# Routing stage: tokens laid out consecutively per partition (residual load and store, output projection, token numbers)

A Trainium2 kernel in raw Bass, reviewed for correctness before it was run.

## The reference

~~~python
import numpy as np
import jax
import jax.numpy as jnp
def _softmax(x, axis=-1):
    return jax.nn.softmax(x, axis=axis)
def _gelu(x):
    return jax.nn.gelu(x, approximate=True)
def _silu(x):
    return jax.nn.silu(x)
def _sigmoid(x):
    return jax.nn.sigmoid(x)
def _layernorm(x, axis=-1, eps=1e-05):
    m = jnp.mean(x, axis=axis, keepdims=True)
    v = jnp.var(x, axis=axis, keepdims=True)
    return (x - m) / jnp.sqrt(v + eps)
def _scatter_add(tgt, idx, src, axis=0):
    return tgt.at[idx].add(src)
def _segment_sum(src, seg, n):
    return jax.ops.segment_sum(src, seg, n)
kernel_name = 'mk_early_fusion_d1_tok_img1024_r4_a8685e'
def setup_inputs(seed: int=0):
    np.random.seed(seed)
    _w = jnp.asarray
    def _rec_inputs():
        import jax
        import jax.numpy as jnp
        _rk = jax.random.key(seed)
        x = -0.00150118 + 0.499729 * jax.random.normal(jax.random.fold_in(_rk, 1), (8, 256, 64, 2), jnp.float32)
        txt = 0.00326275 + 2.8086 * jax.random.normal(jax.random.fold_in(_rk, 2), (8, 512, 256), jnp.float32)
        return (x, txt)
    x, txt = _rec_inputs()
    def _L0_tok_setup():
        import jax, jax.numpy as jnp
        import numpy as np
        import math
        H = 256
        N = 64
        CH = 1
        SEQ_L = 256
        key = jax.random.key(seed)
        k1, k2, k3, k4 = jax.random.split(key, 4)
        log_dt = jax.random.uniform(k1, (H,), dtype=jnp.float32, minval=math.log(0.001), maxval=math.log(0.1))
        inv_A_real = jnp.log(0.5 * jnp.ones((H, N), jnp.float32)) + 0.1 * jax.random.normal(k2, (H, N), dtype=jnp.float32)
        A_imag = jnp.broadcast_to(math.pi * jnp.arange(N, dtype=jnp.float32), (H, N)).copy()
        B_ri = jax.random.normal(k3, (H, N, 2), dtype=jnp.float32) * 0.5
        C_ri = jax.random.normal(k4, (CH, H, N, 2), dtype=jnp.float32) * 0.5
        return {'log_dt': log_dt, 'inv_A_real': inv_A_real, 'A_imag': A_imag, 'B_ri': B_ri, 'C_ri': C_ri, 'L': SEQ_L}
    _L0_tok_all = _L0_tok_setup()
    _L0_tok_in = {k: v for k, v in _L0_tok_all.items() if k in ('log_dt', 'inv_A_real', 'A_imag', 'B_ri')}
    del _L0_tok_all
    def _L0_attn_setup():
        import jax, jax.numpy as jnp
        import numpy as np
        H, KV, DH = (16, 4, 64)
        def _rotate_half(t):
            t1, t2 = (t[..., :DH // 2], t[..., DH // 2:])
            return jnp.concatenate([-t2, t1], axis=-1)
        key = jax.random.key(seed)
        k1, k2, k3, k4, k5 = jax.random.split(key, 5)
        B, L, D = (1, 1024, 256)
        s = 0.02
        return {'x': jax.random.normal(k1, (B, L, D), dtype=jnp.float32), 'Wq': jax.random.normal(k2, (D, H * DH), dtype=jnp.float32) * s, 'Wk': jax.random.normal(k3, (D, KV * DH), dtype=jnp.float32) * s, 'Wv': jax.random.normal(k4, (D, KV * DH), dtype=jnp.float32) * s, 'Wo': jax.random.normal(k5, (H * DH, D), dtype=jnp.float32) * s}
    _L0_attn_all = _L0_attn_setup()
    _L0_attn_in = {k: v for k, v in _L0_attn_all.items() if k in ('Wq', 'Wk', 'Wv', 'Wo')}
    del _L0_attn_all
    def _L0_ffn_setup():
        import jax, jax.numpy as jnp
        import numpy as np
        HIDDEN = 256
        NUM_EXPERTS = 8
        TOP_K = 2
        B, S = (4, 256)
        key = jax.random.key(seed)
        ks = jax.random.split(key, 8)
        H, E = (HIDDEN, NUM_EXPERTS)
        sc = lambda fan_in: 1.0 / np.sqrt(fan_in)
        x = jax.random.normal(ks[0], (B, S, H), dtype=jnp.float32)
        Wr = jax.random.uniform(ks[1], (H, E), minval=-sc(H), maxval=sc(H), dtype=jnp.float32)
        br = jax.random.uniform(ks[2], (E,), minval=-sc(H), maxval=sc(H), dtype=jnp.float32)
        W1 = jax.random.uniform(ks[3], (E, H, 2 * H), minval=-sc(H), maxval=sc(H), dtype=jnp.float32)
        b1 = jax.random.uniform(ks[4], (E, 2 * H), minval=-sc(H), maxval=sc(H), dtype=jnp.float32)
        W2 = jax.random.uniform(ks[5], (E, 2 * H, H), minval=-sc(2 * H), maxval=sc(2 * H), dtype=jnp.float32)
        b2 = jax.random.uniform(ks[6], (E, H), minval=-sc(2 * H), maxval=sc(2 * H), dtype=jnp.float32)
        return {'x': x, 'Wr': Wr, 'br': br, 'W1': W1, 'b1': b1, 'W2': W2, 'b2': b2}
    _L0_ffn_all = _L0_ffn_setup()
    _L0_ffn_in = {k: v for k, v in _L0_ffn_all.items() if k in ('Wr', 'br', 'W1', 'b1', 'W2', 'b2')}
    del _L0_ffn_all
    return {'x': x, 'txt': txt, 'L0_tok_log_dt': _L0_tok_in['log_dt'], 'L0_tok_inv_A_real': _L0_tok_in['inv_A_real'], 'L0_tok_A_imag': _L0_tok_in['A_imag'], 'L0_tok_B_ri': _L0_tok_in['B_ri'], 'L0_attn_Wq': _L0_attn_in['Wq'], 'L0_attn_Wk': _L0_attn_in['Wk'], 'L0_attn_Wv': _L0_attn_in['Wv'], 'L0_attn_Wo': _L0_attn_in['Wo'], 'L0_ffn_Wr': _L0_ffn_in['Wr'], 'L0_ffn_br': _L0_ffn_in['br'], 'L0_ffn_W1': _L0_ffn_in['W1'], 'L0_ffn_b1': _L0_ffn_in['b1'], 'L0_ffn_W2': _L0_ffn_in['W2'], 'L0_ffn_b2': _L0_ffn_in['b2']}
def reference(x, txt, L0_tok_log_dt, L0_tok_inv_A_real, L0_tok_A_imag, L0_tok_B_ri, L0_attn_Wq, L0_attn_Wk, L0_attn_Wv, L0_attn_Wo, L0_ffn_Wr, L0_ffn_br, L0_ffn_W1, L0_ffn_b1, L0_ffn_W2, L0_ffn_b2):
    import jax
    import jax.numpy as jnp
    def _L0_tok_ref(log_dt, inv_A_real, A_imag, B_ri, C_ri, L):
        import jax, jax.numpy as jnp
        import numpy as np
        import math
        H = 256
        N = 64
        CH = 1
        SEQ_L = 256
        dt = jnp.exp(log_dt)
        A = -jnp.exp(inv_A_real) + 1j * A_imag
        B = B_ri[..., 0] + 1j * B_ri[..., 1]
        C = C_ri[..., 0] + 1j * C_ri[..., 1]
        dtA = A * dt[:, None]
        dA = (1.0 + dtA / 2) / (1.0 - dtA / 2)
        C_term = C * B[None]
        log_dA = jnp.log(dA)
        V = jnp.exp(log_dA[:, :, None] * jnp.arange(L))
        K = 2.0 * jnp.einsum('chn,hnl->chl', C_term, V).real
        return K.astype(jnp.float32)
    def _L0_attn_ref(x, Wq, Wk, Wv, Wo):
        import jax, jax.numpy as jnp
        import numpy as np
        H, KV, DH = (16, 4, 64)
        def _rotate_half(t):
            t1, t2 = (t[..., :DH // 2], t[..., DH // 2:])
            return jnp.concatenate([-t2, t1], axis=-1)
        B, L, D = x.shape
        G = H // KV
        q = (x @ Wq).reshape(B, L, H, DH)
        k = (x @ Wk).reshape(B, L, KV, DH)
        v = (x @ Wv).reshape(B, L, KV, DH)
        inv_freq = 1.0 / 10000.0 ** (jnp.arange(0, DH, 2, dtype=jnp.float32) / DH)
        t = jnp.arange(L, dtype=jnp.float32)
        freqs = t[:, None] * inv_freq[None, :]
        emb = jnp.concatenate([freqs, freqs], axis=-1)[None, :, None, :]
        cos, sin = (jnp.cos(emb), jnp.sin(emb))
        q = q * cos + _rotate_half(q) * sin
        k = k * cos + _rotate_half(k) * sin
        qg = q.reshape(B, L, KV, G, DH)
        scale = DH ** (-0.5)
        attn = jnp.einsum('bqkgd,bskd->bkgqs', qg, k) * scale
        attn = jax.nn.softmax(attn, axis=-1)
        out = jnp.einsum('bkgqs,bskd->bqkgd', attn, v).reshape(B, L, H * DH)
        return out @ Wo
    def _L0_ffn_ref(x, Wr, br, W1, b1, W2, b2):
        import jax, jax.numpy as jnp
        import numpy as np
        HIDDEN = 256
        NUM_EXPERTS = 8
        TOP_K = 2
        B, S = (4, 256)
        B_, S_, H = x.shape
        xf = x.reshape(-1, H)
        logits = xf @ Wr + br
        topk_w, topk_idx = jax.lax.top_k(logits, TOP_K)
        topk_w = jax.nn.softmax(topk_w, axis=-1)
        gate = jnp.sum(jax.nn.one_hot(topk_idx, NUM_EXPERTS, dtype=xf.dtype) * topk_w[..., None], axis=1)
        h = jax.nn.relu(jnp.einsum('th,ehf->etf', xf, W1) + b1[:, None, :])
        y = jnp.einsum('etf,efh->eth', h, W2) + b2[:, None, :]
        out = jnp.einsum('te,eth->th', gate, y)
        return out.reshape(B_, S_, H)
    h = _L0_tok_ref(L0_tok_log_dt, L0_tok_inv_A_real, L0_tok_A_imag, L0_tok_B_ri, x, 256)
    h = jnp.concatenate([h, txt], axis=1)
    h = h + _L0_attn_ref(_layernorm(h, axis=-1), L0_attn_Wq, L0_attn_Wk, L0_attn_Wv, L0_attn_Wo)
    h = h + _L0_ffn_ref(_layernorm(h, axis=-1), L0_ffn_Wr, L0_ffn_br, L0_ffn_W1, L0_ffn_b1, L0_ffn_W2, L0_ffn_b2)
    return h
_drawn_inputs = setup_inputs
def setup_inputs(seed=0):
    import zlib
    import numpy as np
    out = dict(_drawn_inputs(seed))
    spreads = {}
    factors = {'L0_tok_inv_A_real': 2.679,
     'L0_attn_Wq': 8.0,
     'L0_attn_Wk': 8.0,
     'L0_attn_Wv': 8.0,
     'L0_attn_Wo': 8.0,
     'L0_ffn_br': 27.488,
     'L0_ffn_b1': 58.103,
     'L0_ffn_b2': 30.701,
     'L0_ffn_Wr': 2.799,
     'L0_ffn_W1': 3.988,
     'L0_ffn_W2': 3.003}
    for name, (base, spread) in spreads.items():
        noise = np.random.default_rng([zlib.crc32(name.encode()), seed]).standard_normal(out[name].shape)
        drawn = base * np.exp(spread * noise) if base else spread * noise
        out[name] = jnp.asarray(drawn.astype(out[name].dtype))
    for name, factor in factors.items():
        out[name] = (out[name] * factor).astype(out[name].dtype)
    return out
~~~

## The kernel before

This version passed the check below.

Parts that the change does not touch are left out, as marked.

~~~python
import math
from contextlib import ExitStack
import numpy as np
import concourse.bass as bass
from concourse import mybir
P = 128
NB, SEQ, D = 8, 768, 256
IMG, TXT = 256, 512
NS = 64
HEADS, KV, DH = 16, 4, 64
GH = HEADS // KV
TT = SEQ // P
IT = IMG // P
KC = D // P
TOK = NB * SEQ
NE, FF, TOPK = 8, 512, 2
FC = FF // P
EPS = 1e-5
LOADED = (5 * KC + 2) * 16
NIT = NB * KV
STRIDE = TOK + P
SLOTS = NE * STRIDE
NT = TOK * TOPK // P + NE - 1
AHEAD = 8
DX = D + 8
# ... lines 26 to 29 left out
ALU = mybir.AluOpType
ACT = mybir.ActivationFunctionType
AX = mybir.AxisListType
# ... lines 33 to 35 left out
class Tally:
# ... lines 37 to 42 left out
    def link(self, ins):
        self.eng.wait_ge(self.sem, self.base + self.mark(ins))
def token_rows(img_d, c):
    return img_d[c].rearrange("r d -> (r d)").rearrange("(q x b) -> x q b", x=16, b=64)
def normalise_rows(v, k, x, ln, tiles):
# ... lines 48 to 66 left out
def vandermonde(nc, sem, io, ident, img_d, wq, wk, wv, wr, br, loaded, x0, ln, x_in, text_ready):
    AN, BN = 4, 64
    GM = NB * AN
    HH = IMG // P
    SL = 16
    SQUARE = [8, 16, 32]
    LOG2E, MAGIC = 1.4426950408889634, 12582912.0
    LN2HI, LN2LO = 0.693359375, -2.12194440e-4
    with ExitStack() as ctx:
        def sb(name, shape, dt=F32):
            return ctx.enter_context(nc.sbuf_tensor(name, shape, dt))
# ... lines 78 to 97 left out
        ps = ctx.enter_context(nc.psum_tensor("ps_v", [P, 8, 512], F32))
# ... lines 99 to 105 left out
        with nc.Block() as block:
            @block.sync
            def _(sp):
                sp.dma_start(logdt[:], io["log_dt"].rearrange("(a p) -> p a", p=P), allow_slow_non_contiguous=True).then_inc(loaded_a, 16)
                sp.dma_start(inva[:], io["inv_A_real"].rearrange("(a p) n -> p a n", p=P)).then_inc(loaded_a, 16)
                sp.dma_start(aim[:], io["A_imag"].rearrange("(a p) n -> p a n", p=P)).then_inc(loaded_a, 16)
                sp.dma_start(bri[:], io["B_ri"].rearrange("(a p) n r -> p a n r", p=P)).then_inc(loaded_a, 16)
                for c in range(NB):
                    sp.dma_start(cnat[:, c], io["x"][c].rearrange("(a p) n r -> p a n r", p=P)).then_inc(loaded_c, 16)
                for c in range(KC):
                    rows = slice(P * c, P * c + P)
                    sp.dma_start(wv[:, c], io["Wv"][rows]).then_inc(loaded, 16)
                    for h in range(2):
                        half = slice(DH // 2 * h, DH // 2 * (h + 1))
                        for w, name in ((wk, "Wk"), (wq, "Wq")):
                            sp.dma_start(w[:, c, h].rearrange("p (x d) -> p x d", d=DH // 2),
                                         io[name][rows].rearrange("p (x d) -> p x d", d=DH)[:, :, half]).then_inc(loaded, 16)
                sp.dma_start(wr[:], io["Wr"].rearrange("(k p) n -> p k n", p=P)).then_inc(loaded, 16)
                sp.dma_start(br[:], io["br"].unsqueeze(0).to_broadcast([P, NE])).then_inc(loaded, 16)
                sp.dma_start(x0[:, IT:TT, :], io["txt"][0].rearrange("(t p) d -> p t d", p=P)).then_inc(x_in, 16)
                for q in range(4):
                    sp.wait_ge(bank_out, 2 * (q + 1))
                    for n in (q, q + 4):
                        sp.dma_start(token_rows(img_d, 0)[:, 8 * n:8 * n + 8, :], kt[0:P:NB, 8 * n:8 * n + 8, :]).then_inc(stored, 16)
                sp.wait_ge(stored, 16 * 8)
                sp.wait_ge(loaded, LOADED)
            @block.gpsimd
            def _(pool):
                pool.memset(ident[:], 0.0).then_inc(id_ready, 1)
                pool.wait_ge(id_ready, 1)
                pool.affine_select(out=ident[:], in_=ident[:], compare_op=ALU.not_equal, fill=1.0, base=0,
                                   pattern=[[-1, P]], channel_multiplier=1).then_inc(id_ready, 1)
            @block.scalar
            def _(act):
# ... lines 140 to 182 left out
            def _(v):
# ... lines 184 to 266 left out
                v.wait_ge(x_in, 16)
                normalise_rows(v, Tally(v, text_dve), x0, ln, range(IT, TT)).then_inc(text_ready, 1)
    return kt
def load_rows(eng, oT, oT_d, oT_in, b, q):
    oT_b = oT_d.rearrange("(b g) p h s -> b p g h s", g=KV)[b]
    for half in range(2):
        tok = slice(SEQ // 2 * half, SEQ // 2 * (half + 1))
        for g in range(KV):
            eng.dma_start(oT[:, q, g, :, tok], oT_b[:, g, :, tok]).then_inc(oT_in[2 * q + half], 16)
def attention(nc, sem, io, ident, img_d, oT_d, wq, wk, wv, loaded, kt, wo, oT, wo_in, oT_in, x, ln, x_in, text_ready):
    STEPS = GH * TT
    HALF = SEQ // 2
    QD = 32
    NQ, NJ = P // QD, SEQ // QD
    HALFSTEPS = STEPS // 2
    RING = 4
    HH = DH // 2
    TURN = [(0, 0), (0, 1), (1, 0), (1, 1)]
    Q_JOBS = [("q", c, h) for c, h in TURN]
    K_JOBS = [("k", c, h) for c, h in TURN]
    N_JOBS = [("n", n, 0) for n in range(3)]
    V_JOBS = [("v", n, 0) for n in range(TT // 2)]
    JOBS = [Q_JOBS, Q_JOBS + N_JOBS, Q_JOBS + K_JOBS, Q_JOBS + V_JOBS]
    FIRST = [("text", 0, 0), ("text", 1, 0), ("k", 1, 0), ("k", 1, 1), ("image", 0, 0), ("k", 0, 0), ("k", 0, 1),
             ("q", 1, 0), ("q", 1, 1), ("q", 0, 0), ("q", 0, 1)] + Q_JOBS
    IMAGE_AT = FIRST.index(("image", 0, 0))
    FIRST_AT = {"q1": 11}
    JOB_AT = {0: [], 4: [19, 21, 23, 25], 7: [19, 19, 21, 21, 23, 23, 25], 8: [19, 19, 21, 21, 23, 23, 25, 25]}
    GROUP = 3
    GROUP_AT = {2 * n + 3: n for n in range(NJ // GROUP)}
    O_AT = {18: (0, 1), 19: (2, 3)}
    INV_AT = 7
    STATS_AT = [(KV - 2, 19), (KV - 2, 21), (KV - 2, 23)]
    STATS_1_AT = [(0, 17), (0, 19), (0, 21)]
    LINKS = 6
    NORMS = 2 * TT + 15
    Q_MOVES, K_MOVES, V_MOVES, V_STORES = 4, 4, NQ, NQ
    with ExitStack() as ctx:
        def sb(name, shape, dt=F32):
            return ctx.enter_context(nc.sbuf_tensor(name, shape, dt))
# ... lines 307 to 321 left out
        inv_d = nc.dram_tensor("inv_d", (QD, NQ, QD), F32, kind="Internal").ap()
        q_d = nc.dram_tensor("q_d", (P, 2, SEQ), F32, kind="Internal").ap()
        v_d = nc.dram_tensor("v_d", (2, KV, QD, NQ, TT, DH), F32, kind="Internal").ap()
        S = ctx.enter_context(nc.psum_tensor("ps_s", [P, 2, 2, 512], F32))
        O = ctx.enter_context(nc.psum_tensor("ps_o", [P, NQ, 512], F32))
# ... lines 327 to 431 left out
        with nc.Block() as block:
            @block.sync
            def _(sp):
                def load(b):
                    sp.dma_start(x[:, 0:IT, :], img_d[b].rearrange("(t p) d -> p t d", p=P)).then_inc(x_in, 16)
                    sp.dma_start(x[:, IT:TT, :], io["txt"][b].rearrange("(t p) d -> p t d", p=P)).then_inc(x_in, 16)
                def move_k(par, g):
                    for r in range(2):
# ... lines 440 to 504 left out
                def next_stage():
# ... lines 506 to 511 left out
                    hold(sp, q_in[1], q_loads(NIT - 1))
                    sp.dma_start(wo[:], io["Wo"].rearrange("(k p) n -> p k n", p=P)).then_inc(wo_in, 16)
                    load_rows(sp, oT, oT_d, oT_in, 0, 0)
                def drain():
# ... lines 516 to 518 left out
                    hold(sp, o_stored, NIT * 16)
                sp.dma_start(x[:, 0:IT, :], img_d[0].rearrange("(t p) d -> p t d", p=P)).then_inc(x_in, 16)
                sp.dma_start(table[:], io["rotary"]).then_inc(table_in, 16)
                for c in range(1, NB):
                    sp.dma_start(token_rows(img_d, c), kt[c:P:NB]).then_inc(rows_stored, 16)
                for r in (1, 0):
                    hold(sp, part["k"], (2 - r) * LINKS)
# ... lines 526 to 536 left out
            def _(pe):
                def project(X, job, c, h, xn, g):
# ... lines 539 to 541 left out
                    elif job == "image":
                        for m in range(4):
                            last = pe.transpose(X[:, P * m:P * m + P], x[:, m % IT, P * (m // IT):P * (m // IT) + P], ident[:])
                    elif job == "n":
                        for m in range(4):
                            k, t = (4 * c + m) // TT, (4 * c + m) % TT
                            last = pe.transpose(X[:, P * m:P * m + P], x[:, t, P * k:P * k + P], ident[:])
                    elif job == "v":
                        for t in range(2):
                            tok = slice(P * (2 * c + t), P * (2 * c + t) + P)
                            for k in range(KC):
                                last = pe.matmul(X[:, KV * DH * t:KV * DH * (t + 1)], xn[:, k, tok], wv[:, k, :], start=(k == 0), stop=(k == KC - 1))
                    else:
                        for k in range(KC):
                            w = wq[:, k, h, P * g:P * g + P] if job == "q" else wk[:, k, h, :]
                            last = pe.matmul(X[:, 0:HALF], w, xn[:, k, HALF * c:HALF * c + HALF], start=(k == 0), stop=(k == KC - 1))
                    last.then_inc(x_done, 1)
                def scores(b, g, s):
# ... lines 560 to 567 left out
                    for r in range(2):
                        rows = slice(DH * r, DH * r + DH)
                        last = pe.matmul(S[:, s % 2, r, 0:HALF], qT[rows, par, 2 * hp + c, P * t:P * t + P], kT[rows, par, :], start=True, stop=True)
                    last.then_inc(scores_ready, 1)
                def values(par, j):
                    for c in range(2):
                        for q in range(NQ):
                            rows = slice(QD * q, QD * q + QD)
                            last = pe.matmul(O[DH * c:DH * c + DH, q, 0:HALF], vrep[rows, j % NQ, j // NQ, :], keys(par, c, j, rows),
                                             start=(j == 0), stop=(j == NJ - 1))
# ... lines 578 to 604 left out
                for n, (job, c, h) in enumerate(FIRST):
                    if n == IMAGE_AT:
                        pe.wait_ge(norm_ready, 1)
                    wait(pe, x_out, n if n in (2, IMAGE_AT + 1) else n - NQ + 1)
                    project(O[:, n % NQ], job, c, h, xT, 0 if n < FIRST_AT["q1"] else 1)
                pe.wait_ge(x_out, FIRST_AT["q1"])
                loop(pe, iteration, drain)
            @block.scalar
            def _(act):
                def evacuate(X, n, job, c, h, free):
# ... lines 615 to 617 left out
                    if job == "text":
                        out = act.activation(xT[:, c, IT * P:SEQ], X, ACT.Copy)
                    elif job == "image":
                        out = act.activation(xT[:, :, 0:IT * P], X.rearrange("p (k s) -> p k s", k=KC), ACT.Copy)
                    elif job == "n":
                        out = act.activation(xT[:].rearrange("p c s -> p (c s)")[:, 4 * P * c:4 * P * (c + 1)], X, ACT.Copy)
                    elif job == "v":
                        out = act.activation(vraw[:, :, 2 * c:2 * c + 2, :].rearrange("p g t d -> p t g d"), X.rearrange("p (t g d) -> p t g d", t=2, g=KV), ACT.Copy)
                    elif job == "q":
                        out = act.activation(raw[:, c, h, :], X[:, 0:HALF], ACT.Copy, scale=DH ** -0.5)
                    else:
                        out = act.activation(raw[:, 2 + c, h, :], X[:, 0:HALF], ACT.Copy)
                    out.then_inc(x_out, 1)
# ... lines 631 to 641 left out
                def copies(b, g, s):
                    for bb, gg, n, (job, c, h) in jobs_at(b, g, s):
# ... lines 644 to 646 left out
                        if job == "k" and h == 0:
                            free = part["k"], bb * (2 * LINKS) + (c + 1 if bb else 2) * LINKS
                        if (job, c) == ("v", 0) and i:
                            free = v_stored, bb * (V_STORES * 16) + V_STORES * 16
                        evacuate(O[:, n % NQ], job_no(bb, gg, n), job, c, h, free)
                def iteration(b, g):
                    i = b * KV + g
                    for s in range(STEPS):
# ... lines 655 to 663 left out
                        elif not first_it(i):
                            copies(b if g else b - 1, (g - 1) % KV, STEPS - 1)
                def drain():
                    exps(NIT - 1, 1, STEPS - 1)
                    for q in range(NQ):
                        copy_o(NIT - 1, q)
                for n, (job, c, h) in enumerate(FIRST):
                    free = (part["q"], (2 - c) * LINKS) if n >= FIRST_AT["q1"] and h == 0 else None
                    evacuate(O[:, n % NQ], n, job, c, h, free)
                loop(act, iteration, drain)
            @block.gpsimd
            def _(pool):
# ... lines 676 to 688 left out
                def iteration(b, g):
# ... lines 690 to 692 left out
                    if not last_it(i):
                        for c in range(2):
                            rotate(pool, "q", c, i * 2 + (2 + c), scratch, jobs_before(b, g, 2 * c + 2), [(q_stored, i * 16)] if i else [(q_first[j], 64) for j in range(GH)])
                    if g == KV - 1 and not last_batch(b):
                        for c in range(2):
# ... lines 698 to 704 left out
            def _(v):
# ... lines 706 to 737 left out
                k = Tally(v, norm_dve)
                normalise_rows(v, k, x, ln, range(IT)).then_inc(norm_ready, 1)
                v.nop().then_inc(norm_dve, NORMS - k.n)
                v.memset(inv[:], 1.0).then_inc(set_ready, 1)
# ... lines 742 to 747 left out
def route(nc, block, sb, PS, sem, io, ident, img_d, oT_d, xs_d, acc_d, oT, oT_in, wo_in, h1, run, base, exp_i, src_i, tail_i, needs_i, held_by, adds_i, wo, wr, br, weights, weights_in, table_ready, adds_ready):
# ... lines 749 to 753 left out
    xn = sb("r_xn", [P, 2, TT, DX])
    xT = sb("r_xT", [P, KC, SEQ])
    lg, m8, i8 = sb("r_lg", [P, TT, NE]), sb("r_m8", [P, TT, 8]), sb("r_i8", [P, TT, 8], U32)
    top = sb("r_top", [P, TT, TOPK])
# ... lines 758 to 762 left out
    gr = sb("r_gr", [P, TT])
    tile_no, pairs, pads = sb("r_tile_no", [P, NT]), sb("r_pairs", [P, NT]), sb("r_pads", [P, DX])
    full, needs_dve = sb("r_full", [P, 1]), sem("r_needs_dve")
    tok_i = sb("r_tok_i", [P, NB, TT], I32)
    dl, ex, den = (sb(f"r_g{n}", [P, TT]) for n in range(3))
    A, XT, L = PS[:, 0:3], PS[:, 3:6], PS[:, 6]
    C = PS[:, 7, 0:2 * TT * NE].rearrange("p (r t e) -> p r t e", r=2, t=TT)
    const = sem("r_const")
    h_in = [sem(f"r_h_in{q}") for q in range(2)]
    oT_free, h1_ready, var_ready, sd_ready, xn_ready = (sem(f"r_{n}") for n in ("oT_free", "h1_ready", "var_ready", "sd_ready", "xn_ready"))
    rstd_ready, run_ready, xn_free = sem("r_rstd_ready"), sem("r_run_ready"), sem("r_xn_free")
    tr_done, xT_ready, lg_done = sem("r_tr_done"), sem("r_xT_ready"), sem("r_lg_done")
    mask_ready, count_done, gap_ready, ex_ready, idx_ready = (sem(f"r_{n}") for n in ("mask_ready", "count_done", "gap_ready", "ex_ready", "idx_ready"))
    table_dve, zeroed = sem("r_table_dve"), [sem(f"r_zeroed{q}") for q in range(2)]
    h_stored, tail_ready, placed = sem("r_h_stored"), sem("r_tail_ready"), sem("r_placed")
    norm_dve, pick_dve, place_dve = sem("r_norm_dve"), sem("r_pick_dve"), sem("r_place_dve")
    scattered = [sem(f"r_scattered{q}") for q in range(2)]
    TURN_AT, LOGITS_AT, COUNTS_AT = 1, 2, 3
    NORM, PICK, PLACE = 2 * TT + 4, 2 * TT + 4, TT + 7
    def loop(iteration, drain, eng):
        iteration(0, 0)
        with eng.Fori(0, (NB - 2) // 2) as k:
            iteration(k * 2 + 1, 1)
            iteration(k * 2 + 2, 0)
        iteration(NB - 1, 1)
        drain()
    first = lambda b: isinstance(b, int) and b == 0
    @block.sync
    def _(sp):
        sp.nop().then_inc(oT_free, 3)
        assert NE == NB
        for b in range(NB):
            if b + 1 < NB:
                sp.wait_ge(oT_free, b * TT + 3)
                load_rows(sp, oT, oT_d, oT_in, b + 1, (b + 1) % 2)
            sp.dma_start(b1[:, b], io["b1"][b].rearrange("(c p) -> p c", p=P), allow_slow_non_contiguous=True).then_inc(weights_in, 16)
            sp.dma_start(w2[:, b], io["W2"][b].rearrange("(c p) f -> p c f", p=P)).then_inc(weights_in, 16)
            sp.dma_start(b2[:, b], io["b2"][b].unsqueeze(0).to_broadcast([P, D])).then_inc(weights_in, 16)
        sp.wait_ge(weights_in, 3 * NE * 16)
        sp.wait_ge(tail_ready, 1)
        for x in range(0, NE, 2):
            row = sp.value_load(tail_i[0:1, x:x + 1], min_val=x * STRIDE, max_val=x * STRIDE + TOK)
            sp.dma_start(xs_d[bass.ds(row, P), :], pads[:]).then_inc(zeroed[0], 16)
        sp.wait_ge(table_ready, 1)
    @block.gpsimd
    def _(pool):
        pool.memset(ones[:], 1.0).then_inc(const, 1)
        pool.wait_ge(const, 1)
        pool.affine_select(out=below[:], in_=ones[:], compare_op=ALU.is_gt, fill=0.0, base=0,
                           pattern=[[1, P]], channel_multiplier=-1).then_inc(const, 1)
        pool.iota(eight[:], [[1, NE]], base=0, channel_multiplier=0, allow_small_or_imprecise_dtypes=True).then_inc(const, 1)
        pool.iota(base[:], [[STRIDE, NE]], base=0, channel_multiplier=0, allow_small_or_imprecise_dtypes=True).then_inc(const, 1)
        pool.iota(tile_no[:], [[1, NT]], base=0, channel_multiplier=0, allow_small_or_imprecise_dtypes=True).then_inc(const, 1)
        pool.memset(pads[:], 0.0).then_inc(const, 1)
        pool.memset(xn[:, :, :, D + 5:DX], 0.0).then_inc(const, 1)
        pool.iota(tok_i[:], [[SEQ, NB], [P, TT]], base=0, channel_multiplier=1).then_inc(const, 1)
        pool.wait_ge(const, 6)
        pool.memset(pads[:, D + 1:D + 1 + TOPK], -2.0).then_inc(const, 1)
        pool.iota(pads[:, D:D + 1].bitcast(I32), [[0, 1]], base=TOK, channel_multiplier=1).then_inc(const, 1)
        pool.iota(pairs[:, 1:NT], [[16, NT // 2], [0, 2]], base=0, channel_multiplier=0, allow_small_or_imprecise_dtypes=True).then_inc(const, 1)
        pool.nop().then_inc(xn_free, 2)
        def scatter(b, k, q):
            hold(pool, idx_ready, b + 2)
            for t in range(TT):
                if not (isinstance(b, int) and b == NB - 1):
                    paced = (b + 1) * TT + COUNTS_AT + 4 + t
                    hold(pool, h1_ready, min(paced, NB * TT + 3) if isinstance(b, int) else paced)
                for e in range(TOPK):
                    pool.indirect_dma_start(out=xs_d, out_offset=bass.IndirectOffsetOnAxis(ap=idx[:, q, e, t:t + 1], axis=0),
                                            in_=xn[:, q, t, :], in_offset=None).then_inc(scattered[q], 16)
            pool.wait_ge(scattered[q], k * (TT * TOPK * 16) + TT * TOPK * 16)
            if isinstance(b, int) and b >= NB - 2:
                if b == NB - 1:
                    for r in range(2):
                        pool.wait_ge(zeroed[r], 16 * (NE // 2))
                pool.nop().then_inc(placed, 1)
            else:
                pool.nop().then_inc(xn_free, 1)
        with pool.Fori(0, NB // 2 - 1) as k:
            for q in range(2):
                scatter(k * 2 + q, k, q)
        for q in range(2):
            scatter(NB - 2 + q, NB // 2 - 1, q)
    @block.tensor
    def _(pe):
        def project(b, q, t, beside=None):
            pe.wait_ge(oT_in[2 * q + t // 3], (b >> 1) * (KV * 16) + KV * 16)
            pe.wait_ge(h1_ready, b * TT + t + 1)
            for c in range(KV * 2):
                last = pe.matmul(A[:, t % 3, 0:D], oT[:, q, c // 2, c % 2, P * t:P * t + P], wo[:, c, :], start=(c == 0), stop=(c == KV * 2 - 1))
                if beside is not None and c >= KV * 2 - TT:
                    logits(beside, [c - (KV * 2 - TT)])
            last.then_inc(oT_free, 1)
        def turn(b, q):
            pe.wait_ge(xn_ready, b + 1)
            for n in range(3):
                for m in range(4):
                    c, t = (4 * n + m) // TT, (4 * n + m) % TT
                    last = pe.transpose(XT[:, n, P * m:P * m + P], xn[:, q, t, P * c:P * c + P], ident[:])
                last.then_inc(tr_done, 1)
        def logits(b, tiles):
            if 0 in tiles:
                pe.wait_ge(xT_ready, b * 3 + 3)
                pe.wait_ge(mask_ready, b + 1)
            for t in tiles:
                for c in range(KC):
                    last = pe.matmul(L[:, NE * t:NE * t + NE], xT[:, c, P * t:P * t + P], wr[:, c, :], start=(c == 0), stop=(c == KC - 1))
            if TT - 1 in tiles:
                last.then_inc(lg_done, 1)
        def counts(b):
            pe.wait_ge(const, 2)
            pe.wait_ge(mask_ready, b + 2)
            pe.wait_ge(idx_ready, b + 1)
            m = mask[:].rearrange("p t e -> p (t e)")
            pe.matmul(C[:, 0].rearrange("p t e -> p (t e)"), below[:], m, start=True, stop=True)
            pe.matmul(C[:, 1].rearrange("p t e -> p (t e)"), ones[:], m, start=True, stop=True).then_inc(count_done, 1)
        def iteration(b, q):
            for t in range(TT):
                project(b, q, t, b - 1 if not first(b) and t == LOGITS_AT else None)
                if not first(b) and t == TURN_AT:
                    turn(b - 1, 1 - q)
                if not first(b) and t == COUNTS_AT:
                    counts(b - 1)
        def drain():
            turn(NB - 1, 1)
            logits(NB - 1, range(TT))
            counts(NB - 1)
        pe.wait_ge(wo_in, 16)
        loop(iteration, drain, pe)
    @block.scalar
    def _(act):
        def root(b):
            act.wait_ge(var_ready, b + 1)
            act.activation(sd[:], ve[:], ACT.Sqrt).then_inc(sd_ready, 1)
        def turned(b):
            for n in range(3):
                act.wait_ge(tr_done, b * 3 + n + 1)
                act.activation(xT[:].rearrange("p c s -> p (c s)")[:, 512 * n:512 * n + 512], XT[:, n], ACT.Copy).then_inc(xT_ready, 1)
        def exp_gap(b):
            act.wait_ge(gap_ready, b + 1)
            act.activation(ex[:], dl[:], ACT.Exp).then_inc(ex_ready, 1)
        def store(b):
            act.wait_ge(h1_ready, b * TT + (TT + 3))
            act.dma_start(acc_d[bass.ds(b * SEQ, SEQ), :].rearrange("(t p) d -> p t d", p=P), h1[:, b]).then_inc(h_stored, 16)
        def load(b, q):
            act.dma_start(h1[:, b, 0:IT, :], img_d[b].rearrange("(t p) d -> p t d", p=P)).then_inc(h_in[q], 16)
            act.dma_start(h1[:, b, IT:TT, :], io["txt"][b].rearrange("(t p) d -> p t d", p=P)).then_inc(h_in[q], 16)
        def iteration(b, q):
            if not first(b):
                turned(b - 1)
                if not isinstance(b, int):
                    load(b + 1, 1 - q)
                exp_gap(b - 1)
            root(b)
            store(b)
        load(0, 0)
        load(1, 1)
        def drain():
            turned(NB - 1)
            exp_gap(NB - 1)
            act.wait_ge(tail_ready, 1)
            for x in range(1, NE, 2):
                row = act.value_load(tail_i[0:1, x:x + 1], min_val=x * STRIDE, max_val=x * STRIDE + TOK)
                act.dma_start(xs_d[bass.ds(row, P), :], pads[:]).then_inc(zeroed[1], 16)
        loop(iteration, drain, act)
    @block.vector
    def _(v):
        def add(b, q, t):
            if t == 0:
                v.wait_ge(h_in[q], (b >> 1) * 32 + 32)
            if t < TT:
                v.wait_ge(oT_free, b * TT + t + 4)
                v.tensor_tensor(h1[:, b, t, :], A[:, t % 3, 0:D], h1[:, b, t, :], ALU.add).then_inc(h1_ready, 1)
            if t > 0:
                hold(v, h1_ready, b * TT + t + 3)
                v.bn_stats(st[:, t - 1, :], h1[:, b, t - 1, :]).then_inc(norm_dve, 1)
        def norm(b, q):
            k = Tally(v, norm_dve, b * NORM)
# ... lines 941 to 955 left out
            for t in range(TT):
                last = v.tensor_scalar(xn[:, q, t, 0:D], h1[:, b, t, :], mv[:, t, 0:1], rstd[:, t:t + 1], ALU.subtract, ALU.mult)
            last.then_inc(xn_ready, 1)
        def choose(b):
# ... lines 960 to 977 left out
        def place(b, q):
# ... lines 979 to 981 left out
            k.link(v.reciprocal(gr[:], den[:]))
            v.tensor_copy(xn[:, q, :, D].bitcast(I32), tok_i[:, b, :])
            v.tensor_copy(xn[:, q, :, D + 1:D + 1 + TOPK], top[:])
            v.tensor_copy(xn[:, q, :, D + 3], gr[:])
# ... lines 986 to 988 left out
            for t in range(TT):
                out = off[:, t + 1, :] if t < TT - 1 else run[:]
                k.link(v.tensor_tensor(out, off[:, t, :], C[:, 1, t, :], ALU.add))
            k.link(v.tensor_tensor(slot[:], off[:], C[:, 0], ALU.add))
# ... lines 993 to 1017 left out
        v.nop().then_inc(idx_ready, 1)
        v.wait_ge(const, 11)
        v.tensor_copy(run[:], base[:]).then_inc(run_ready, 1)
        v.wait_ge(run_ready, 1)
        loop(iteration, drain, v)
    return placed, h_stored
def tile_table(v, sb, dve, run, base, j, pairs, exp_i, src_i, held_by, adds_i, rows_ready):
    n, cnt, end = sb("t_n", [P, NE]), sb("t_cnt", [P, NE]), sb("t_end", [P, NE])
# ... lines 1026 to 1050 left out
def experts(nc, block, sb, PS, sem, io, ident, xs_d, acc_d, exp_i, src_i, needs_i, held_by, adds_i, weights, placed, h_stored, table_ready, adds_ready):
    RING = 4
# ... lines 1053 to 1058 left out
    X, H, Y = PS[:, 0:2], PS[:, 2:4], PS[:, 4:6]
# ... lines 1060 to 1078 left out
    def at(table, j):
        return table[0:1, bass.ds(j, 1)]
    @block.sync
    def _(sp):
        def load(j, n):
# ... lines 1084 to 1086 left out
            row = sp.value_load(at(src_i, j), min_val=0, max_val=SLOTS - P)
            sp.dma_start(x[:, n, :], xs_d[bass.ds(row, P), :]).then_inc(x_in[n], 16)
        def load_w1(j, n):
            ex = sp.value_load(at(exp_i, j), min_val=0, max_val=NE - 1)
            sp.dma_start(w1[:, n], io["W1"][bass.ds(ex, 1)].rearrange("o (c p) f -> p (o c) f", p=P)).then_inc(w1_in[n], 16)
        for n in range(RING):
            load(n, n)
# ... lines 1094 to 1107 left out
    def _(pe):
# ... lines 1109 to 1124 left out
        def down(j, q, ex):
            pe.wait_ge(hT_ready, j + 1)
            wait(pe, y_ready, j - 1)
            for c in range(FC):
                last = pe.matmul(Y[:, q, 0:D], hT[:, q, P * c:P * c + P], w2[:, bass.ds(ex, 1), c, :], start=(c == 0), stop=(c == FC - 1))
            last.then_inc(y_done, 1)
        def expert(j):
# ... lines 1132 to 1152 left out
            wait(act, y_done, j - 1)
            for f in range(FC):
                last = act.activation(hT[:, q, P * f:P * f + P], H[:, q, P * f:P * f + P], ACT.Relu, bias=b1_now[:, n, f:f + 1], scale=1.0)
            last.then_inc(hT_ready, 1)
        def tile(j, n):
            q = n % 2
            if more(j, 1):
                copy_x(j + 1, 1 - q)
            relu_h(j, n)
        copy_x(0, 0)
        loop(act, tile)
    @block.gpsimd
    def _(pool):
        def tile(j, n):
            q = n % 2
            if not (isinstance(j, int) and j < 3):
                others = pool.value_load(at(adds_i, j), min_val=16, max_val=(NT // 2 + 1) * 16)
            hold(pool, y_ready, j + 1)
            if not (isinstance(j, int) and j < 2):
                hold(pool, added[q], (j >> 1) * 16)
            if isinstance(j, int) and j in (1, 2):
                pool.wait_ge(added[1 - q], 16)
            elif not (isinstance(j, int) and j == 0):
                hold(pool, added[1 - q], others)
            pool.indirect_dma_start(out=acc_d, out_offset=bass.IndirectOffsetOnAxis(ap=row_i[:, n:n + 1], axis=0),
                                    in_=y[:, n, :], in_offset=None, compute_op=ALU.add, bounds_check=TOK - 1, oob_is_err=False).then_inc(added[q], 16)
        pool.wait_ge(adds_ready, 1)
        pool.wait_ge(h_stored, 16 * NB)
        loop(pool, tile)
    @block.vector
    def _(v):
        def bias_h(j, n):
            ex = v.value_load(at(exp_i, j), min_val=0, max_val=NE - 1)
            wait(v, hT_ready, j - RING + 1)
            v.tensor_copy(b1_now[:, n, :], b1[:, bass.ds(ex, 1), :].rearrange("p o f -> p (o f)")).then_inc(b1_ready, 1)
        def bias_y(j, n):
            q = n % 2
            ex = v.value_load(at(exp_i, j), min_val=0, max_val=NE - 1)
            v.wait_ge(y_done, j + 1)
            v.tensor_tensor(y[:, n, :], Y[:, q, 0:D], b2[:, bass.ds(ex, 1), :].rearrange("p o f -> p (o f)"), ALU.add).then_inc(bias_ready, 1)
            hold(v, bias_ready, j + 1)
            v.tensor_scalar(y[:, n, :], y[:, n, :], gate[:, n:n + 1], None, ALU.mult).then_inc(y_ready, 1)
        def gates(j, n):
            hold(v, x_in[n], (j >> 2) * 16 + 16)
            if not (isinstance(j, int) and j < RING):
                hold(v, added[n % 2], ((j - RING) >> 1) * 16 + 16)
            v.tensor_copy(row_i[:, n:n + 1], x[:, n, D:D + 1].bitcast(U32))
            v.tensor_tensor(is_it[:, n, :], x[:, n, D + 1:D + 1 + TOPK], held_by[:, bass.ds(j, 1)].to_broadcast([P, TOPK]), ALU.is_equal).then_inc(gate_dve, 1)
            hold(v, gate_dve, j * 2 + 1)
            v.tensor_tensor(share[:, n, :], is_it[:, n, :], x[:, n, D + 3:D + 3 + TOPK], ALU.mult).then_inc(gate_dve, 1)
            hold(v, gate_dve, j * 2 + 2)
            v.tensor_tensor(gate[:, n:n + 1], share[:, n, 0:1], share[:, n, 1:2], ALU.add).then_inc(gate_ready, 1)
        def tile(j, n):
            bias_h(j, n)
            gates(j, n)
# ... lines 1208 to 1212 left out
def program(nc, x, txt, log_dt, inv_A_real, A_imag, B_ri, Wq, Wk, Wv, Wo, Wr, br, W1, b1, W2, b2, rotary, out):
    io = dict(x=x, txt=txt, log_dt=log_dt, inv_A_real=inv_A_real, A_imag=A_imag, B_ri=B_ri, Wo=Wo, Wr=Wr, br=br,
              W1=W1, b1=b1, W2=W2, b2=b2, rotary=rotary, Wq=Wq, Wk=Wk, Wv=Wv)
    img_d = nc.dram_tensor("img_d", (NB, IMG, D), F32, kind="Internal").ap()
    oT_d = nc.dram_tensor("oT_d", (NIT, P, 2, SEQ), F32, kind="Internal").ap()
    acc_d = out.rearrange("b s d -> (b s) d")
    xs_d = nc.dram_tensor("xs_d", (SLOTS, DX), F32, kind="Internal").ap()
    with ExitStack() as ctx:
        def sb(name, shape, dt=F32):
            return ctx.enter_context(nc.sbuf_tensor(name, shape, dt))
        def sem(name):
            return ctx.enter_context(nc.semaphore(name))
        ident = sb("ident", [P, P])
        wr, br = sb("wr", [P, KC, NE]), sb("br", [P, NE])
        with ExitStack() as ahead:
            wo = ahead.enter_context(nc.sbuf_tensor("wo", [P, KV * 2, D], F32))
            oT = ahead.enter_context(nc.sbuf_tensor("r_oT", [P, 2, KV, 2, SEQ], F32))
        wo_in, oT_in = sem("r_wo_in"), [sem(f"r_oT_in{q}") for q in range(4)]
        with ExitStack() as held:
            def early(name, shape):
                return held.enter_context(nc.sbuf_tensor(name, shape, F32))
# ... lines 1234 to 1237 left out
            x_in, text_ready = sem("a_x_in"), sem("a_text_ready")
            kt = vandermonde(nc, sem, io, ident, img_d, wq, wk, wv, wr, br, loaded, x0, ln, x_in, text_ready)
            attention(nc, sem, io, ident, img_d, oT_d, wq, wk, wv, loaded, kt, wo, oT, wo_in, oT_in, x0, ln, x_in, text_ready)
        room = sb("room", [P, KV * 2 * D + 2 * KV * 2 * SEQ])
        h1 = sb("h1", [P, NB, TT, D])
        run, base = sb("run", [P, NE]), sb("base", [P, NE])
        exp_i, src_i = sb("exp_i", [P, NT], I32), sb("src_i", [P, NT], I32)
# ... lines 1245 to 1248 left out
        PS = ctx.enter_context(nc.psum_tensor("ps_r", [P, 8, 512], F32))
        table_ready = sem("r_table_ready")
        with nc.Block() as block:
            placed, h_stored = route(nc, block, sb, PS, sem, io, ident, img_d, oT_d, xs_d, acc_d, oT, oT_in, wo_in, h1, run, base, exp_i, src_i, tail_i, needs_i, held_by, adds_i, wo, wr, br, weights, sem("weights_in"), table_ready, adds_ready)
            experts(nc, block, sb, PS, sem, io, ident, xs_d, acc_d, exp_i, src_i, needs_i, held_by, adds_i, weights, placed, h_stored, table_ready, adds_ready)
def rotary_tables():
    f = np.float32
    inv_freq = (f(1.0) / f(10000.0) ** (np.arange(0, DH, 2, dtype=f) / f(DH))).astype(f)
    angle = inv_freq[:, None] * np.arange(SEQ, dtype=f)[None, :]
    return np.ascontiguousarray(np.tile(np.stack([np.cos(angle), np.sin(angle)], 1), (P // (DH // 2), 1, 1)).astype(f))
_INS = ["x", "txt", "L0_tok_log_dt", "L0_tok_inv_A_real", "L0_tok_A_imag", "L0_tok_B_ri",
        "L0_attn_Wq", "L0_attn_Wk", "L0_attn_Wv", "L0_attn_Wo",
        "L0_ffn_Wr", "L0_ffn_br", "L0_ffn_W1", "L0_ffn_b1", "L0_ffn_W2", "L0_ffn_b2"]
def kernel(**inputs):
# ... lines 1263 to 1268 left out
    for name, a in [(n, inputs[n]) for n in _INS] + [("rotary", rotary_tables())]:
        a = _np.ascontiguousarray(a)
        arrays[f"in_{name}_dram"] = a
        args.append(nc.dram_tensor(f"in_{name}_dram", a.shape, _mybir.dt.from_np(a.dtype), kind="ExternalInput").ap())
    args.append(nc.dram_tensor("out_0_dram", (NB, SEQ, D), F32, kind="ExternalOutput").ap())
# ... lines 1274 to 1277 left out
~~~

## The change

The routing stage held token `128*t + p` of a batch at partition `p` of tile `t`, so each residual load and store moved separate 1 KiB rows. The new version gives each partition consecutive tokens, two of the image part and four of the text part, so a partition's share of each DMA is one contiguous run of 2 KiB or 4 KiB. A helper `tokens(t)` picks the matching strided columns of the attention output as the stationary operand of the projection. The token numbers in `tok_i` follow the same map, and the store is split into an image DMA and a text DMA, with its final count doubled.

~~~diff
--- before.py
+++ after.py
@@ -786,8 +786,10 @@
             iteration(k * 2 + 2, 0)
         iteration(NB - 1, 1)
         drain()
     first = lambda b: isinstance(b, int) and b == 0
+    def tokens(t):
+        return slice(t, IMG, IT) if t < IT else slice(IMG + t - IT, SEQ, TT - IT)
     @block.sync
     def _(sp):
         sp.nop().then_inc(oT_free, 3)
         assert NE == NB
@@ -814,9 +816,10 @@
         pool.iota(base[:], [[STRIDE, NE]], base=0, channel_multiplier=0, allow_small_or_imprecise_dtypes=True).then_inc(const, 1)
         pool.iota(tile_no[:], [[1, NT]], base=0, channel_multiplier=0, allow_small_or_imprecise_dtypes=True).then_inc(const, 1)
         pool.memset(pads[:], 0.0).then_inc(const, 1)
         pool.memset(xn[:, :, :, D + 5:DX], 0.0).then_inc(const, 1)
-        pool.iota(tok_i[:], [[SEQ, NB], [P, TT]], base=0, channel_multiplier=1).then_inc(const, 1)
+        pool.iota(tok_i[:, :, 0:IT], [[SEQ, NB], [1, IT]], base=0, channel_multiplier=IT)
+        pool.iota(tok_i[:, :, IT:TT], [[SEQ, NB], [1, TT - IT]], base=IMG, channel_multiplier=TT - IT).then_inc(const, 1)
         pool.wait_ge(const, 6)
         pool.memset(pads[:, D + 1:D + 1 + TOPK], -2.0).then_inc(const, 1)
         pool.iota(pads[:, D:D + 1].bitcast(I32), [[0, 1]], base=TOK, channel_multiplier=1).then_inc(const, 1)
         pool.iota(pairs[:, 1:NT], [[16, NT // 2], [0, 2]], base=0, channel_multiplier=0, allow_small_or_imprecise_dtypes=True).then_inc(const, 1)
@@ -848,9 +851,9 @@
         def project(b, q, t, beside=None):
             pe.wait_ge(oT_in[2 * q + t // 3], (b >> 1) * (KV * 16) + KV * 16)
             pe.wait_ge(h1_ready, b * TT + t + 1)
             for c in range(KV * 2):
-                last = pe.matmul(A[:, t % 3, 0:D], oT[:, q, c // 2, c % 2, P * t:P * t + P], wo[:, c, :], start=(c == 0), stop=(c == KV * 2 - 1))
+                last = pe.matmul(A[:, t % 3, 0:D], oT[:, q, c // 2, c % 2, tokens(t)], wo[:, c, :], start=(c == 0), stop=(c == KV * 2 - 1))
                 if beside is not None and c >= KV * 2 - TT:
                     logits(beside, [c - (KV * 2 - TT)])
             last.then_inc(oT_free, 1)
         def turn(b, q):
@@ -902,12 +905,13 @@
             act.wait_ge(gap_ready, b + 1)
             act.activation(ex[:], dl[:], ACT.Exp).then_inc(ex_ready, 1)
         def store(b):
             act.wait_ge(h1_ready, b * TT + (TT + 3))
-            act.dma_start(acc_d[bass.ds(b * SEQ, SEQ), :].rearrange("(t p) d -> p t d", p=P), h1[:, b]).then_inc(h_stored, 16)
+            act.dma_start(acc_d[bass.ds(b * SEQ, IMG), :].rearrange("(p t) d -> p t d", p=P), h1[:, b, 0:IT, :]).then_inc(h_stored, 16)
+            act.dma_start(acc_d[bass.ds(b * SEQ + IMG, SEQ - IMG), :].rearrange("(p t) d -> p t d", p=P), h1[:, b, IT:TT, :]).then_inc(h_stored, 16)
         def load(b, q):
-            act.dma_start(h1[:, b, 0:IT, :], img_d[b].rearrange("(t p) d -> p t d", p=P)).then_inc(h_in[q], 16)
-            act.dma_start(h1[:, b, IT:TT, :], io["txt"][b].rearrange("(t p) d -> p t d", p=P)).then_inc(h_in[q], 16)
+            act.dma_start(h1[:, b, 0:IT, :], img_d[b].rearrange("(p t) d -> p t d", p=P)).then_inc(h_in[q], 16)
+            act.dma_start(h1[:, b, IT:TT, :], io["txt"][b].rearrange("(p t) d -> p t d", p=P)).then_inc(h_in[q], 16)
         def iteration(b, q):
             if not first(b):
                 turned(b - 1)
                 if not isinstance(b, int):
@@ -1176,9 +1180,9 @@
                 hold(pool, added[1 - q], others)
             pool.indirect_dma_start(out=acc_d, out_offset=bass.IndirectOffsetOnAxis(ap=row_i[:, n:n + 1], axis=0),
                                     in_=y[:, n, :], in_offset=None, compute_op=ALU.add, bounds_check=TOK - 1, oob_is_err=False).then_inc(added[q], 16)
         pool.wait_ge(adds_ready, 1)
-        pool.wait_ge(h_stored, 16 * NB)
+        pool.wait_ge(h_stored, 32 * NB)
         loop(pool, tile)
     @block.vector
     def _(v):
         def bias_h(j, n):
~~~

## The check

The check is the build for the chip, then a run in the instruction-level simulator with its race detector on. The run must end, and the outputs must be finite and agree with the reference within bounds. The ways it can end:

A. it passes
B. a data race: two accesses to the same memory (SBUF, PSUM or DRAM) that nothing orders, a PSUM bank conflict among them
C. a semaphore race: a wait that different increments can meet, or an increment or clear that is not ordered with a wait and can change what the wait sees
D. deadlock or hang: instructions wait on each other for ever, whether the build finds the cycle, the simulator stops, or the run times out
E. NaN or inf turns up in an output or on the way
F. wrong values: finite, but they differ from the reference by more than the check allows
G. a read of memory that was never written or still holds another tile's data, or an access out of bounds
H. the build refuses the kernel: no space, an operand or instruction that the hardware rules do not allow, or a check of the builder such as low-precision accumulation
I. the chip stops the program with an error

## The review, before the run

**New map.** For `t < 2`, tile `t` holds tokens `t, t+2, …, t+254`. For `t >= 2`, it holds `256+(t-2)+4p`, up to token 767 for `t = 5`. Every slice has 128 elements and the six slices cover 768 tokens once.

**Layout agreement, safe.**
- `img_d[b].rearrange("(p t) d -> p t d", p=P)` puts token `2p+t` in `h1[p, b, t]`. The text load puts `256+4p+(t-2)` there.
- The iotas give `768b + t + 2p` and `256 + 768b + (t-2) + 4p`, which are the same tokens.
- The two stores use the same split.
- Logits, counts, slots and scatter work per (partition, tile), so a permutation within a batch only changes the row order in `xs_d`. The scatter-add returns each row by its token number.

**Semaphore counts, safe.**
- `h_in[q]` still gains 32 per batch.
- `h_stored` now gains 32 per batch, and the wait is `32 * NB`.
- `const` still reaches 11: only the second of the two iotas increments. The first precedes it on the same in-order engine, the pattern already used where only the last of several instructions increments.

**`h1` and PSUM, safe.** The store still waits for `h1_ready` at `b * TT + (TT + 3)`, after the last add of the batch. The banks `A[:, t % 3]` and their `h1_ready` / `oT_free` handshake are untouched.

**Build, safe.** The stationary operand becomes a step of 2 or 4 fp32 elements along the free dimension, and its partitions still come from dim 0. The DMA shapes match on both sides.

**`oT`, the least trusted place.** `load_rows` fills a slot in two halves of the token axis: `tok = slice(SEQ // 2 * half, SEQ // 2 * (half + 1))`, that is 0–383 and 384–767. Each half has four DMAs and its own semaphore, `oT_in[2 * q + half]`. The reader waits with `pe.wait_ge(oT_in[2 * q + t // 3], (b >> 1) * (KV * 16) + KV * 16)`.

Under the old map, tiles 0–2 were columns 0–383 and tiles 3–5 were 384–767, so `t // 3` named the right half. Under the new map:
- `t = 0, 1`: columns 0–255, half 0, wait on half 0. Good.
- `t = 2`: columns 256, 260, …, 764. The first 32 lie in half 0 and the other 96 (384–764) in half 1. The wait is `2 // 3 = 0`, half 0 only.
- `t = 3, 4, 5`: columns in both halves. The wait is on half 1, and PE has already waited for half 0 at `t = 0`. Good.

So at `t = 2` of every batch, PE reads 96 columns per partition and head pair that the half-1 DMAs write, without having waited for them.

Other edges that might cover the read:
- `pe.wait_ge(h1_ready, b * TT + t + 1)` follows vector adds, which depend on `h_in` and earlier projections.
- `wo_in` is a different DMA.
- Sync's `oT_free` wait orders the overwrite after earlier reads, and does not order the fill before the new read.
- The previous batch's half-1 wait concerns the other slot's semaphore.
- Queue order does not help. Half 1 is issued after half 0, and the Trainium skill (DMA: Bandwidth & Descriptors) says that only a DMA's full completion count shows that its data has landed.

For batch 1, `load_rows` is issued at the start of the routing block and batch 1's tile 2 runs a whole batch of projections later. The data has therefore probably landed in simulated time, and the values may well come out right. The race detector asks for an ordering, and the code has none until PE waits for half 1 at `t = 3`. Waiting for half 1 from `t = IT` onward would close the gap.

**Numerics.** The eight-term sum per output is unchanged.

Chances: A 5%, B 88%, C 1%, D 1%, E 1%, F 1%, G 2%, H 1%, I 0%.

Forecast: B

## The result

The version failed with a data race.

~~~text
RaceCondition: Single-core race (core 0)
READ(r_oT) without proper synchronization with prior op WRITE(r_oT) that updates r_oT_in3 to 16, but this READ only waited on r_oT_in3 >= 0. The prior op is SDMA packets on HWDGE queue of SP (qSPDynamicHW) engines 0,1,2,3,4,5,6,7,8,9,10,11,12,13,14,15 (#752 on engine 0).
Prior Instruction I-20097 :  SP DMACopy out=[dt.float32@r_oT_set+6528:[[12288, 128], [768, 2], [1, 384]]] in=[dt.float32@oT_d_set+786816:[[768, 256], [1, 1], [1, 384]]] queue=qSPDynamicHW mode=Copy oob_is_err=True cce_op=AluOpType.bypass single_packet=False ant_dge_precooked=False  update:S[r_oT_in3]+=16
Current Instruction I-20621 :  PE Matmult wait:S[r_h1_ready]>=R[PE_tmp_20618] out=[dt.float32@ps_r_set+1024:[[4096, 128], [1, 256]]] in=[dt.float32@wo_set:[[2048, 128], [1, 256]], dt.float32@r_oT_set+6400:[[12288, 128], [4, 128]]] start_tensor_calc=True stop_tensor_calc=False tile_size=(128, 128) tile_position=(0, 0) 
~~~

## The repair

A later version passed the same check. Against the failing version:

~~~diff
--- before.py
+++ after.py
@@ -264,19 +264,19 @@
                     mark(v.tensor_tensor(gre[:, heads], t1, t2, ALU.add))
                     v.tensor_tensor(gim[:, heads], t4, t3, ALU.subtract).then_inc(g_ready, 1)
                     v.wait_ge(g_ready, q + 1)
                 v.wait_ge(x_in, 16)
                 normalise_rows(v, Tally(v, text_dve), x0, ln, range(IT, TT)).then_inc(text_ready, 1)
     return kt
 def load_rows(eng, oT, oT_d, oT_in, b, q):
     oT_b = oT_d.rearrange("(b g) p h s -> b p g h s", g=KV)[b]
     for half in range(2):
-        tok = slice(SEQ // 2 * half, SEQ // 2 * (half + 1))
+        tok = slice(IMG, SEQ) if half else slice(0, IMG)
         for g in range(KV):
             eng.dma_start(oT[:, q, g, :, tok], oT_b[:, g, :, tok]).then_inc(oT_in[2 * q + half], 16)
 def attention(nc, sem, io, ident, img_d, oT_d, wq, wk, wv, loaded, kt, wo, oT, wo_in, oT_in, x, ln, x_in, text_ready):
     STEPS = GH * TT
     HALF = SEQ // 2
     QD = 32
     NQ, NJ = P // QD, SEQ // QD
     HALFSTEPS = STEPS // 2
     RING = 4
@@ -843,19 +843,19 @@
                 pool.nop().then_inc(xn_free, 1)
         with pool.Fori(0, NB // 2 - 1) as k:
             for q in range(2):
                 scatter(k * 2 + q, k, q)
         for q in range(2):
             scatter(NB - 2 + q, NB // 2 - 1, q)
     @block.tensor
     def _(pe):
         def project(b, q, t, beside=None):
-            pe.wait_ge(oT_in[2 * q + t // 3], (b >> 1) * (KV * 16) + KV * 16)
+            pe.wait_ge(oT_in[2 * q + (t >= IT)], (b >> 1) * (KV * 16) + KV * 16)
             pe.wait_ge(h1_ready, b * TT + t + 1)
             for c in range(KV * 2):
                 last = pe.matmul(A[:, t % 3, 0:D], oT[:, q, c // 2, c % 2, tokens(t)], wo[:, c, :], start=(c == 0), stop=(c == KV * 2 - 1))
                 if beside is not None and c >= KV * 2 - TT:
                     logits(beside, [c - (KV * 2 - TT)])
             last.then_inc(oT_free, 1)
         def turn(b, q):
             pe.wait_ge(xn_ready, b + 1)
             for n in range(3):
~~~

## Which parts matter

Each of these was run through the same check:

- only the part of the repair at lines 273 to 273 (from `tok = slice(SEQ // 2 * half, SEQ // 2 * (half + 1))`) of the failing version: failed with a data race, as before
- only the part of the repair at lines 852 to 852 (from `pe.wait_ge(oT_in[2 * q + t // 3], (b >> 1) * (KV * 16) + KV * 16)`) of the failing version: passed the check

## Why

**The cause.** `load_rows` fills a slot of `oT` in two halves of the token axis, `tok = slice(SEQ // 2 * half, SEQ // 2 * (half + 1))`. These are columns 0–383 and 384–767. Each half is four DMAs on its own semaphore, `oT_in[2 * q + half]`.

The reader chooses which half to wait for with `pe.wait_ge(oT_in[2 * q + t // 3], (b >> 1) * (KV * 16) + KV * 16)`. That choice fitted the old operand `P * t:P * t + P`, where tiles 0–2 were exactly columns 0–383. The change replaced the operand by `tokens(t)` and left the wait alone.

For `t = 2`, `tokens(2)` is columns 256, 260, …, 764. Of these, 32 are below 384 and 96 are in half 1. `2 // 3` is 0, so PE waits for half 0 only.

**The message, decoded.**
- One partition of `r_oT` holds 2 × 4 × 2 × 768 = 12288 elements, and the slot stride is 6144.
- The read starts at 6400 = 6144 + 256 with step 4 and count 128. That is `q = 1`, `c = 0`, `tokens(2)`. Its output offset 1024 is bank 2, which is `t % 3` for `t = 2`.
- The write starts at 6528 = 6144 + 384: slot 1, `g = 0`, half 1. Its source offset 786816 is 4 × 196608 + 384, so it is row 4 of `oT_d`, batch 1.
- The write raises `oT_in[3]` to 16.

PE first waits on `oT_in[3]` at `t = 3` of batch 1, for (1 >> 1) × 64 + 64 = 64. Batch 0 uses only `oT_in[0]` and `oT_in[1]`. At tile 2 of batch 1 (the loop's trip `k = 0`) PE has therefore waited for `oT_in[3]` only up to 0, as the message says. The matmul's own wait on `h1_ready` orders nothing against this fill.

**The repair.** The new wait, `oT_in[2 * q + (t >= IT)]`, is the cure. Run alone, it passed. With the old 384/384 split, tiles 0 and 1 read columns 0–255, which half 0 covers. Tiles 2–5 read from both halves; PE waited for half 0 at `t = 0` and now waits for half 1 from `t = 2`. The read is truly ordered after the fill, so the check is not merely silenced.

The new split in `load_rows`, `slice(IMG, SEQ) if half else slice(0, IMG)`, does not remove the race. Run alone, it failed with a data race as before. With the old `t // 3`, all 128 columns of tile 2 would then lie in half 1, whose semaphore is still not waited for. Together with the new wait, it makes each half hold exactly the columns that its tiles read, so tiles 0 and 1 no longer wait for columns 256–383. Any gain in time is not run.

**Not settled.** The message names batch 1. The same arithmetic applies to batch 0, whose rows are loaded at the end of the attention stage, yet no report names it. PE reaches tile 2 of batch 0 before tile 2 of batch 1. Whether something in the lines left out orders that load, or the detector passed over it for another reason, is not shown. Whether the failing version would have given right values is also not shown.

## On a chip

It could do harm: the page "DMA: Bandwidth & Descriptors" of the Trainium skill says that only a DMA's full semaphore count shows that its data has landed, so PE could multiply stale columns of `r_oT` and give wrong sums with no error. The code issues the batch 1 load at the start of the routing block, a whole batch of projections ahead, so the data may well be there in time; no chip run is shown.

## The review in hindsight

The review was right. The deciding step was to list the columns of each tile against the 384-column halves: "The first 32 lie in half 0 and the other 96 (384–764) in half 1. The wait is `2 // 3 = 0`, half 0 only." It then went through `h1_ready`, `wo_in`, `oT_free`, the other slot's semaphore and queue order, and found that none of them orders the read. The tool names the same tile and the same half.

Its proposed fix, to wait for half 1 from `t = IT` onward, is the part of the repair that passed when run alone.

One statement goes further than the evidence for batch 0: "at `t = 2` of every batch". The report shows batch 1, and the printed waits leave the same gap in the later batches, but the load for batch 0 is issued in another stage, of which some lines are left out.

## What to carry to other kernels

When a change permutes which columns a tile reads, recompute the range each tile touches and compare it with the range each fill semaphore covers. An index such as `t // 3` in a wait encodes the old layout and does not follow the new slices. A strided slice can span several separately loaded pieces, so the read must be ordered after every one of them. Moving the split of the loads without moving the wait did not help here: that part alone still raced, while the corrected wait alone passed.
